# A change to a kernel

A Trainium2 kernel in raw Bass. Each change is traced through the code before it is run; then its result is given, and at the end why.

## The inputs

From the reference program:

~~~python
kernel_name = 'mk_dlrm_tower_d1_rec_r8_42eb0e'
~~~

The reference program's inputs, by name, type and shape:

~~~text
dense_ctx: float32 [512, 16]
ids: int32 [512, 39]
tbl_0: float32 [125000, 16]
tbl_1: float32 [12500, 16]
tbl_2: float32 [1250, 16]
tbl_3: float32 [1000, 16]
tbl_4: float32 [1250, 16]
tbl_5: float32 [1000, 16]
tbl_6: float32 [125000, 16]
tbl_7: float32 [1250, 16]
tbl_8: float32 [1250, 16]
tbl_9: float32 [125000, 16]
tbl_10: float32 [125000, 16]
tbl_11: float32 [12500, 16]
tbl_12: float32 [1250, 16]
tbl_13: float32 [125000, 16]
tbl_14: float32 [1000, 16]
tbl_15: float32 [125000, 16]
tbl_16: float32 [1250, 16]
tbl_17: float32 [1000, 16]
tbl_18: float32 [1250, 16]
tbl_19: float32 [1250, 16]
tbl_20: float32 [1000, 16]
tbl_21: float32 [1250, 16]
tbl_22: float32 [1000, 16]
tbl_23: float32 [125000, 16]
tbl_24: float32 [125000, 16]
tbl_25: float32 [1250, 16]
tbl_26: float32 [1250, 16]
tbl_27: float32 [125000, 16]
tbl_28: float32 [1000, 16]
tbl_29: float32 [125000, 16]
tbl_30: float32 [1250, 16]
tbl_31: float32 [1000, 16]
tbl_32: float32 [1250, 16]
tbl_33: float32 [1000, 16]
tbl_34: float32 [1250, 16]
tbl_35: float32 [125000, 16]
tbl_36: float32 [125000, 16]
tbl_37: float32 [1250, 16]
tbl_38: float32 [1250, 16]
W_top1: float32 [272, 512]
b_top1: float32 [512]
W_top2: float32 [512, 256]
b_top2: float32 [256]
W_top3: float32 [256, 1]
L0_rec_W0: float32 [1, 1521, 128]
L0_rec_W1: float32 [1, 4992, 128]
~~~

## The kernel

This version passes the check below. Parts that the changes do not touch are left out, as marked.

~~~python
from contextlib import ExitStack
import concourse.bass as bass
from concourse import mybir
F32 = mybir.dt.float32
BF16 = mybir.dt.bfloat16
F16 = mybir.dt.float16
F32R = mybir.dt.float32r
I32 = mybir.dt.int32
U8 = mybir.dt.uint8
ACT = mybir.ActivationFunctionType
ALU = mybir.AluOpType
B, M, D = 512, 39, 16
H = 128
CH = 128
NCH = B // CH
BB = 32
NB = CH // BB
GB = 8
NG = BB // GB
COLS = BB * D
P3 = 3 * M
PAIRS = M * (M + 1) // 2
NT = -(-PAIRS // 128)
FULL = NT - 1
LEFT = PAIRS - 128 * FULL
ROWS = [128] * FULL + [96]
# ... lines 27 to 39 stand in the diff
VOCAB = [125000, 12500, 1250, 1000, 1250, 1000, 125000, 1250, 1250, 125000, 125000, 12500, 1250, 125000, 1000, 125000,
         1250, 1000, 1250, 1250, 1000, 1250, 1000, 125000, 125000, 1250, 1250, 125000, 1000, 125000, 1250, 1000, 1250,
         1000, 1250, 125000, 125000, 1250, 1250]
# ... lines 43 to 48 stand in the diff
        def sb(name, shape, dt=F32):
            return ctx.enter_context(nc.sbuf_tensor(name, shape, dt))
        def bank(name):
            return ctx.enter_context(nc.psum_tensor(name, [128, 512], F32))
        def sem(name):
            return ctx.enter_context(nc.semaphore(name))
        ids_sb = sb("ids_sb", [128, NCH * M], I32)
        pair_w = sb("pair_w", [128, NT, H])
# ... lines 57 to 62 stand in the diff
        wt2 = sb("wt2", [128, M1, F2])
        bt2 = sb("bt2", [128, M2])
        wt3 = sb("wt3", [128, M2])
        dense_sb = sb("dense_sb", [DENSE, B])
        idb = sb("idb", [128, 128], BF16)
# ... lines 68 to 74 stand in the diff
        with ExitStack() as early:
            def sb_early(name, shape, dt=F32):
                return early.enter_context(nc.sbuf_tensor(name, shape, dt))
            wa = sb_early("wa", [128, NT, H])
# ... lines 79 to 81 left out
            ids_h = sb_early("ids_h", [NS, B], F16)
            eye_f = sb_early("eye_f", [NS, NS])
            eye_h = sb_early("eye_h", [NS, NS], F16)
# ... lines 85 to 101 stand in the diff
        y_sb = sb("y_sb", [1, B])
        w1_sb = sb("w1_sb", [128, M, H])
        pair_bank = [bank("pair_bank0"), bank("pair_bank1")]
        turn_bank = bank("turn_bank")
        x1_bank = bank("x1_bank")
        x1_turn_bank = bank("x1_turn_bank")
        g_bank = [bank("g_bank0"), bank("g_bank1")]
        misc_bank = bank("misc_bank")
        h1_banks = ([turn_bank] * M1, [pair_bank[0], pair_bank[1], x1_bank, misc_bank])
        h2_banks = ([turn_bank] * M2, [turn_bank, g_bank[0]])
# ... lines 112 to 117 stand in the diff
        eye_in = sem("eye_in")
# ... lines 119 to 121 left out
        tab_in = [sem(f"tab_in{n}") for n in range(len(SETS))]
        small_ids_ok = sem("small_ids_ok")
        tab_hi = sem("tab_hi")
        tab_low = sem("tab_low")
        onehot_done = sem("onehot_done")
        looked_up = sem("looked_up")
        looked_ok = sem("looked_ok")
        low_ok = sem("low_ok")
# ... lines 130 to 135 stand in the diff
        split_left = sem("split_left")
        split_mid = sem("split_mid")
        split_done = sem("split_done")
        turned = sem("turned")
        x3_a = sem("x3_a")
        x3_b = sem("x3_b")
        pair_sel = sem("pair_sel")
        sq_done = sem("sq_done")
        hi_act = sem("hi_act")
        hi_dve = sem("hi_dve")
        lo_done = sem("lo_done")
        pair_w_sum = sem("pair_w_sum")
        touched = sem("touched")
        pair_w_done = sem("pair_w_done")
        pair_w_split = sem("pair_w_split")
        xs_ones = sem("xs_ones")
        xt_done = sem("xt_done")
        xs_hi_done = sem("xs_hi_done")
# ... lines 154 to 160 stand in the diff
        x1_done = sem("x1_done")
        g_mm = sem("g_mm")
# ... lines 163 to 173 left out
        def wait(eng, s, value):
            if value > 0:
# ... lines 176 to 181 stand in the diff
        def pieces(c):
# ... lines 183 to 192 stand in the diff
        block = ctx.enter_context(nc.Block())
        @block.sync
        def _(sp):
            def spread(k):
                sp.wait_ge(xs_lo_done, k + 1)
# ... lines 198 to 203 left out
            sp.dma_start(ids_i[:, :], small_ids).then_inc(ids_t_in, 16)
            sp.dma_start(eye_f[:, :], ident_f[0:NS, 0:NS]).then_inc(eye_in, 16)
            sp.dma_start(row_id[:, :, :], row_ids).then_inc(row_id_in, 16)
            for n, (f0, w, rows) in enumerate(SETS):
# ... lines 208 to 233 stand in the diff
        @block.gpsimd
# ... lines 235 to 241 stand in the diff
                        in_offset=bass.IndirectOffsetOnAxis(ap=ids_sb[:, c * M + f:c * M + f + 1], axis=0),
                    ).then_inc(gathered[c], 16)
        @block.tensor
        def _(pe):
            def turn(c, half, to):
                pe.wait_ge(split_first_done, pieces(c))
                pe.wait_ge(split_mid, pieces(c))
# ... lines 249 to 260 stand in the diff
                pe.matmul(pair_bank[n % 2][0:ROWS[t], :], sel[:, t, 0:ROWS[t]], block_rows(k),
                          start=True, stop=True).then_inc(pair_sel, 1)
            def turn_x(k):
                wait(pe, xs_lo_done, k)
                pe.wait_ge(x3_b, k // NB + 1)
                for g in range(NG):
# ... lines 267 to 286 stand in the diff
            def contract_d(k, g):
                if g == 0:
                    pe.wait_ge(x1_rounded, k + 1)
                    pe.wait_ge(xblk_done[k % 2], SPREAD * (k // 2 + 1))
                wait(pe, g_dve if g % 2 else g_act, 2 * k + g // 2)
# ... lines 292 to 302 stand in the diff
                    pe.wait_ge(g_dve, 2 * NB * (c + 1))
                    wait(pe, y_kept, c)
                for i in range(i0, i1):
                    mm = pe.matmul(turn_bank[:, 0:CH], w1_sb[:, i, :], g_sb[:, c % 2, i, :], start=(i == 0), stop=(i == M - 1))
                if i1 == M:
                    mm.then_inc(z2_mm, 1)
# ... lines 309 to 315 left out
            def mlp1(c):
                pe.wait_ge(z2_done, c + 1)
                for m in range(M1):
                    for part in range(3):
                        mm = h1_part(c, m, part)
                    mm.then_inc(h1_mm, 1)
# ... lines 322 to 337 left out
            def mlp3(c, last=False):
                if not last:
                    pe.wait_ge(h2_done, M2 * (c + 1))
                for q in range(M2):
                    if last:
                        pe.wait_ge(h2_done, M2 * c + q + 1)
# ... lines 344 to 379 stand in the diff
                               eye_h[:, f:f + 1].to_broadcast([NS, SP]), ids_h[:, 0:CH], start=True, stop=True)
# ... lines 381 to 393 stand in the diff
                for r in range(rows):
                    pe.wait_ge(onehot_done, sum(at[2] for at in SETS[:n]) + r + 1)
                    for f in range(w):
                        mm = pe.matmul(look_bank[n][:, f * 3 * D:(f + 1) * 3 * D], onehot[n][:, r, f, :],
# ... lines 398 to 426 stand in the diff
            mlp3(NCH - 2)
            pe.wait_ge(xs_lo_done, K)
# ... lines 429 to 434 left out
            mlp2(NCH - 1, True)
            mlp3(NCH - 1, True)
        @block.vector
# ... lines 438 to 445 stand in the diff
                x = emb[:, c * M * D + f0 * D:c * M * D + f1 * D]
                dve.tensor_tensor(rest[:, fields], x, upper(x), ALU.subtract).then_inc(split_left, 1)
            def split_lo(c, f0=0, f1=M):
# ... lines 449 to 455 stand in the diff
                dve.wait_ge(small_ids_ok, n + 1)
                for r in range(rows):
# ... lines 458 to 497 stand in the diff
                dve.tensor_tensor(xs[:, k % 2, 1, :, 0:M], x_turned, xs[:, k % 2, 0, :, 0:M],
                                  ALU.subtract).then_inc(xs_lo_done, 1)
# ... lines 500 to 506 stand in the diff
                dve.tensor_copy(g_cols(k, g), g_bank[g % 2][:, 0:GC].rearrange("p (b i) -> p i b", b=GB)).then_inc(g_dve, 1)
            def relu1(c, last=False):
                for m in range(M1):
# ... lines 510 to 538 stand in the diff
                           0.0).then_inc(xblk_zero, 1)
# ... lines 540 to 542 left out
            dve.tensor_scalar(xs[:, :, 0, :, M], xs[:, :, 0, :, M].bitcast(F32), 1.0, None, ALU.add).then_inc(xs_ones, 1)
# ... lines 544 to 575 stand in the diff
            take_x1_lo(K - 1)
            keep_g(K - 1, 1)
            keep_g(K - 1, 3)
            relu1(NCH - 1, True)
        @block.scalar
        def _(act):
            def keep_turned(c):
                act.wait_ge(turned, 2 * c + 2)
                act.activation(x3[:, c % 2, :, D // 2:D, :].rearrange("p g d b -> p d g b"),
# ... lines 585 to 626 stand in the diff
                x_turned = misc_bank[:, 0:NG * MO].rearrange("p (g i) -> p g i", g=NG)[:, :, 0:M]
                act.activation(xs[:, k % 2, 0, :, 0:M], x_turned, ACT.Copy).then_inc(xs_hi_done, 1)
            def keep_g(k, g):
                act.wait_ge(g_mm, NG * k + g + 1)
                act.activation(g_cols(k, g), g_bank[g % 2][:, 0:GC].rearrange("p (b i) -> p i b", b=GB),
                               ACT.Copy).then_inc(g_act, 1)
            def keep_z2(c):
                act.wait_ge(z2_mm, c + 1)
                act.activation(z2[:, :], turn_bank[:, 0:CH], ACT.Copy).then_inc(z2_done, 1)
            def relu2(c, last=False):
                for m in range(M2):
                    act.wait_ge(h2_mm, M2 * c + (m + 1 if last else M2))
                    act.activation(h2[:, m, :], h2_banks[last][m][:, m * CH:(m + 1) * CH], ACT.Relu,
                                   bias=bt2[:, m:m + 1]).then_inc(h2_done, 1)
# ... lines 641 to 674 stand in the diff
                    act.wait_ge(id_spread, bank + 1)
                    cols = slice(bank * 4 * CH, min((bank + 1) * 4, NS) * CH)
                    last = act.activation(small_ids_h[:, cols], id_bank[bank][0:SP, 0:cols.stop - cols.start], ACT.Copy)
                last.then_inc(small_ids_ok, 1)
            def keep_table(n):
                act.wait_ge(tab_in[n], 32)
                f, r = SETS[n][1:]
                act.activation(tab_parts[n][:, :, :, 0, :].rearrange("p f r d -> p (f r) d"),
                               upper(tab[n][:, :, :, :].rearrange("p f r d -> p (f r d)")).rearrange("p (n d) -> p n d", d=D),
# ... lines 684 to 694 stand in the diff
            act.activation(ids_h[:, :], ids_i[:, :], ACT.Copy).then_inc(ids_t_ok, 1)
# ... lines 696 to 700 left out
# ... lines 701 to 722 stand in the diff
            keep_x1h(K - 1)
            keep_g(K - 2, 2)
            keep_x1(K - 1)
            keep_y(NCH - 2)
            keep_g(K - 1, 0)
            keep_g(K - 1, 2)
            keep_z2(NCH - 1)
# ... lines 730 to 751 left out
    for n, (_, _, rows) in enumerate(SETS):
# ... lines 753 to 756 left out
    at = np.array(ORDER)
# ... lines 758 to 774 left out
    w1 = give("w1", x["L0_rec_W1"][0].reshape(M, H, H)[ORDER].reshape(M * H, H))
    w_top1 = give("w_top1", x["W_top1"][:2 * H])
    w_dense = give("w_dense", x["W_top1"][2 * H:])
    b_top1 = give("b_top1", x["b_top1"].reshape(M1, 128).T)
    w_top2 = give("w_top2", x["W_top2"])
    b_top2 = give("b_top2", x["b_top2"].reshape(M2, 128).T)
    w_top3 = give("w_top3", x["W_top3"].reshape(M2, 128).T)
    dense_t = give("dense_t", x["dense_ctx"].T)
    ident_f = give("ident_f", np.eye(128, dtype=np.float32))
    ident_b = give("ident_b", np.eye(128, dtype=ml_dtypes.bfloat16))
# ... lines 785 to 789 left out
~~~

## The check

Each version is built for the chip and then run in the instruction-level simulator with its race detector on. The run must end, and the outputs must be finite and agree with the reference within bounds. A version can fail by a data race, a semaphore race, a deadlock, NaN or inf, wrong values, a read of memory that it has not written, or a refusal by the build. The simulator fills memory that was never written with NaN and refuses most reads of bytes that still belong to an earlier tile.

## Change 1, to the kernel above

~~~diff
--- before.py
+++ after.py
@@ -27,13 +27,16 @@
 DVE_ROUNDS = (1, 3, 5)
 ACT_TO = [n - sum(m < n for m in DVE_ROUNDS) for n in range(NT + 1)]
 DVE_TO = [n - ACT_TO[n] for n in range(NT + 1)]
-DVE_X1_AT = 2
 LAG = 2
+LAG1 = 4
 MO = M + 1
 GC = MO * GB
 SPREAD = 16 * GB
 K = NCH * NB
+TILES = NT * K
 RING = 4
+RING2 = 8
+HOT = 5
 DENSE, F1, F2 = 16, 512, 256
 M1, M2 = F1 // 128, F2 // 128
 SP = 125
@@ -43,6 +46,7 @@
 ORDER = [f for v in (1250, 1000) for f in range(M) if VOCAB[f] == v] + [f for f in range(M) if VOCAB[f] > 1250]
 SETS = [(0, 8, 10), (8, 8, 10), (16, 9, 8)]
 NS = 25
+LOOKED = (3, 1, 1, 0)
 def build_tower(nc, ids, tables, pair_w_a, pair_w_b, touches, select, w1, w_top1, w_dense, b_top1, w_top2, b_top2, w_top3,
                 dense_t, ident_b, ident_f, small_ids, row_ids, small_tables, y):
     with ExitStack() as ctx:
@@ -57,6 +61,12 @@
         pair_w_hi = sb("pair_w_hi", [128, NT, H], F32R)
         pair_w_lo = sb("pair_w_lo", [128, FULL, H], F32R)
         sel = sb("sel", [P3, NT, 128], BF16)
+        later_ids = sb("later_ids", [SP, NCH - 2, 8, CH], F16)
+        row_id = sb("row_id", [SP, len(SETS), 10])
+        tab_parts0 = sb("tab_parts0", [SP, 8, 10, 3, D], BF16)
+        later_hot = sb("later_hot", [SP, HOT, 8, CH], BF16)
+        later_looked = sb("later_looked", [128, 8, 3, D])
+        later_low = sb("later_low", [128, 8 * D], I32)
         wt1 = sb("wt1", [128, 2, F1])
         wtd = sb("wtd", [DENSE, F1])
         bt1 = sb("bt1", [128, M1])
@@ -68,7 +78,7 @@
         idf = sb("idf", [128, 128])
         emb = sb("emb", [128, NCH * M * D])
         rest = sb("rest", [128, M * D])
-        parts = sb("parts", [128, 3, M, D], BF16)
+        parts = sb("parts", [128, D, 3, M], BF16)
         x3 = sb("x3", [P3, 2, NB * NG, D, GB], BF16)
         xs = sb("xs", [128, 2, 2, NG, MO], F32R)
         xblk = sb("xblk", [128, 2, 2, NG, GB, MO], F32R)
@@ -85,17 +95,16 @@
             small_ids_h = sb_early("small_ids_h", [SP, NS * CH], F16)
             looked = sb_early("looked", [128, NS, 3, D])
             low_word = sb_early("low_word", [128, NS * D], I32)
-            row_id = sb_early("row_id", [SP, len(SETS), 10])
             tab = [sb_early(f"tab{n}", [SP, w, rows, D]) for n, (_, w, rows) in enumerate(SETS)]
-            tab_parts = [sb_early(f"tab_parts{n}", [SP, w, rows, 3, D], BF16) for n, (_, w, rows) in enumerate(SETS)]
+            tab_parts = [tab_parts0] + [sb_early(f"tab_parts{n}", [SP, *SETS[n][1:], 3, D], BF16) for n in (1, 2)]
             onehot = [sb_early(f"onehot{n}", [SP, rows, w, CH], BF16) for n, (_, w, rows) in enumerate(SETS)]
         prod = sb("prod", [128, RING, COLS])
-        prod_hi = sb("prod_hi", [128, 2, NT, COLS], F32R)
-        prod_lo = sb("prod_lo", [128, 2, FULL, COLS], F32R)
+        prod_hi = sb("prod_hi", [128, RING2, COLS], F32R)
+        prod_lo = sb("prod_lo", [128, RING2, COLS], F32R)
         g_sb = sb("g_sb", [128, 2, MO, CH])
         x1h = sb("x1h", [H, COLS])
-        x1_hi = sb("x1_hi", [128, 2, NG * H], F32R)
-        x1_lo = sb("x1_lo", [128, 2, NG * H], F32R)
+        x1_hi = sb("x1_hi", [128, NG * H], F32R)
+        x1_lo = sb("x1_lo", [128, NG * H], F32R)
         z2 = sb("z2", [128, CH])
         h1 = sb("h1", [128, M1, CH])
         h2 = sb("h2", [128, M2, CH])
@@ -112,6 +121,7 @@
         y_bank = (turn_bank, g_bank[1])
         look_bank = [turn_bank, x1_bank, g_bank[1]]
         id_bank = look_bank + [misc_bank, pair_bank[0], pair_bank[1], g_bank[0]]
+        later_id_bank = [misc_bank, pair_bank[0], turn_bank, pair_bank[1]]
         ids_in = sem("ids_in")
         pair_w_in = sem("pair_w_in")
         row_id_in = sem("row_id_in")
@@ -130,6 +140,7 @@
         words_done = sem("words_done")
         small_in = sem("small_in")
         w1_in = sem("w1_in")
+        idf_in = sem("idf_in")
         mlp_in = sem("mlp_in")
         gathered = [sem(f"gathered{c}") for c in range(NCH)]
         split_first_done = sem("split_first_done")
@@ -154,7 +165,11 @@
         xs_lo_done = sem("xs_lo_done")
         xblk_zero = sem("xblk_zero")
         xblk_done = [sem("xblk_done0"), sem("xblk_done1")]
-        x1_mm = sem("x1_mm")
+        l1_done = sem("l1_done")
+        later_spread = sem("later_spread")
+        later_ids_ok = sem("later_ids_ok")
+        later_hot_done = sem("later_hot_done")
+        later_row = sem("later_row")
         x1_kept = sem("x1_kept")
         x1_turned = sem("x1_turned")
         x1_rounded = sem("x1_rounded")
@@ -176,6 +191,8 @@
                 eng.wait_ge(s, value)
         def upper(ap):
             return ap.bitcast(BF16).rearrange("p (n two) -> p n two", two=2)[:, :, 1]
+        def by_d(ap):
+            return ap.rearrange("p (i d) -> p d i", d=D)
         def low_bytes(ap):
             return ap.rearrange("p f r d -> p (f r d)").bitcast(U8).rearrange(
                 "p (n d four) -> p n four d", d=D, four=4)[:, :, 0:2, :]
@@ -183,10 +200,18 @@
             return c + 2
         def id_banks(n):
             return -(-(SETS[n][0] + SETS[n][1]) // 4)
+        def first_gathered(c):
+            return (0, 8, 16, NS)[LOOKED[c]]
+        def lookups(c):
+            return sum(LOOKED[:c + 1])
         def gathers(c):
-            return 16 * (M if c else M - NS)
+            return 16 * (M - first_gathered(c))
         def block_rows(k):
             return x3[:, k // NB % 2, k % NB * NG:(k % NB + 1) * NG, :, :].rearrange("p g d b -> p (g d b)")
+        def hi(n):
+            return prod_hi[0:ROWS[n % NT], n % RING2, :]
+        def lo(n):
+            return prod_lo[:, n % RING2, :] if n % NT < FULL else prod_hi[32:64, n % RING2, :]
         def g_cols(k, g):
             b0 = (k % NB) * BB + g * GB
             return g_sb[:, k // NB % 2, :, b0:b0 + GB]
@@ -208,26 +233,33 @@
                 by_p = small_tables[n].rearrange("f (p r) d -> p f (r d)", p=SP)
                 for at in (slice(0, 112), slice(112, SP)):
                     sp.dma_start(tab[n][at, :, :, :], by_p[at]).then_inc(tab_in[n], 16)
+            sp.dma_start(idb[:, :], ident_b).then_inc(small_in, 16)
+            sp.wait_ge(onehot_done, 14)
             sp.dma_start(wa[:, :, :], pair_w_a).then_inc(pair_w_in, 16)
             sp.dma_start(wb[:, :, :], pair_w_b).then_inc(pair_w_in, 16)
             sp.dma_start(touch[:, :, :], touches).then_inc(pair_w_in, 16)
             sp.dma_start(sel[:, :, :], select).then_inc(small_in, 16)
-            sp.dma_start(idb[:, :], ident_b).then_inc(small_in, 16)
-            sp.dma_start(idf[:, :], ident_f).then_inc(small_in, 16)
-            sp.wait_ge(looked_up, len(SETS))
-            sp.dma_start(w1_sb[:, :, :], w1.rearrange("(i j) h -> j i h", i=M)).then_inc(w1_in, 16)
-            sp.dma_start(wt1[:, :, :], w_top1.rearrange("(k p) n -> p k n", p=128)).then_inc(mlp_in, 16)
-            sp.dma_start(wtd[:, :], w_dense).then_inc(mlp_in, 16)
-            sp.dma_start(bt1[:, :], b_top1).then_inc(mlp_in, 16)
-            sp.dma_start(wt2[:, :, :], w_top2.rearrange("(k p) n -> p k n", p=128)).then_inc(mlp_in, 16)
-            sp.dma_start(bt2[:, :], b_top2).then_inc(mlp_in, 16)
-            sp.dma_start(wt3[:, :], w_top3).then_inc(mlp_in, 16)
-            sp.dma_start(dense_sb[:, :], dense_t).then_inc(mlp_in, 16)
+            sp.wait_ge(gathered[0], gathers(0))
+            sp.dma_start(idf[:, :], ident_f).then_inc(idf_in, 16)
             sp.wait_ge(xs_ones, 1)
             for k in range(K):
                 if k < 2:
                     sp.wait_ge(xblk_zero, 2 + k)
                 spread(k)
+                if k == 0:
+                    sp.wait_ge(touched, 1)
+                    sp.wait_ge(looked_up, len(SETS))
+                    sp.wait_ge(pair_w_sum, 1)
+                    sp.dma_start(w1_sb[:, :, :], w1.rearrange("(i j) h -> j i h", i=M)).then_inc(w1_in, 16)
+                if k == 1:
+                    sp.dma_start(wt1[:, :, :], w_top1.rearrange("(k p) n -> p k n", p=128)).then_inc(mlp_in, 16)
+                    sp.dma_start(wtd[:, :], w_dense).then_inc(mlp_in, 16)
+                    sp.dma_start(bt1[:, :], b_top1).then_inc(mlp_in, 16)
+                if k == 2:
+                    sp.dma_start(wt2[:, :, :], w_top2.rearrange("(k p) n -> p k n", p=128)).then_inc(mlp_in, 16)
+                    sp.dma_start(bt2[:, :], b_top2).then_inc(mlp_in, 16)
+                    sp.dma_start(wt3[:, :], w_top3).then_inc(mlp_in, 16)
+                    sp.dma_start(dense_sb[:, :], dense_t).then_inc(mlp_in, 16)
             sp.wait_ge(y_kept, NCH)
             sp.dma_start(y, y_sb[:, :]).then_inc(y_out, 16)
             sp.wait_ge(y_out, 16)
@@ -235,7 +267,7 @@
         def _(pool):
             pool.wait_ge(ids_in, 16)
             for c in range(NCH):
-                for f in range(0 if c else NS, M):
+                for f in range(first_gathered(c), M):
                     at = (c * M + f) * D
                     pool.indirect_dma_start(
                         out=emb[:, at:at + D], out_offset=None, in_=tables[f],
@@ -249,12 +281,12 @@
                 pe.wait_ge(split_done, pieces(c))
                 out = to[0:P3, :].bitcast(BF16).rearrange("p (d b) -> p d b", b=CH)
                 for d in range(D // 2):
-                    mm = pe.transpose(out[:, d, :], parts[:, :, :, half * D // 2 + d].rearrange("b q i -> b (q i)"),
+                    mm = pe.transpose(out[:, d, :], parts[:, half * D // 2 + d, :, :].rearrange("b q i -> b (q i)"),
                                       idb[:, :])
                 mm.then_inc(turned, 1)
-            def select_pair(k, t):
-                n = NT * k + t
-                if t == 0 and k % NB == 0:
+            def select_pair(n):
+                k, t = divmod(n, NT)
+                if n % (NT * NB) == 0:
                     pe.wait_ge(x3_a, k // NB + 1)
                     pe.wait_ge(x3_b, k // NB + 1)
                 wait(pe, sq_done, n - 1)
@@ -267,20 +299,23 @@
                     mm = pe.matmul(misc_bank[:, g * MO:g * MO + M], block_rows(k)[:, g * H:(g + 1) * H],
                                    sel[:, 0, 0:M], start=True, stop=True)
                 mm.then_inc(xt_done, 1)
-            def layer1(k, t):
-                pe.wait_ge(lo_done, NT * k + t + 1)
+            def layer1(n):
+                k, t = divmod(n, NT)
+                pe.wait_ge(lo_done, n + 1)
                 if t == 0:
                     wait(pe, x1_kept, k)
                 p = slice(0, ROWS[t])
-                mm = pe.matmul(x1_bank[:, :], pair_w_hi[p, t, :], prod_hi[p, k % 2, t, :], start=(t == 0), stop=(t == FULL))
+                mm = pe.matmul(x1_bank[:, :], pair_w_hi[p, t, :], hi(n), start=(t == 0), stop=(t == FULL))
                 if t < FULL:
-                    pe.matmul(x1_bank[:, :], pair_w_hi[p, t, :], prod_lo[p, k % 2, t, :], start=False, stop=False)
-                    pe.matmul(x1_bank[:, :], pair_w_lo[p, t, :], prod_hi[p, k % 2, t, :], start=False, stop=False)
-                else:
-                    mm.then_inc(x1_mm, 1)
+                    pe.matmul(x1_bank[:, :], pair_w_hi[p, t, :], lo(n), start=False, stop=False)
+                    mm = pe.matmul(x1_bank[:, :], pair_w_lo[p, t, :], hi(n), start=False, stop=False)
+                mm.then_inc(l1_done, 1)
             def turn_x1(k):
                 pe.wait_ge(x1_kept, k + 1)
                 wait(pe, x1_done, 2 * k)
+                c, j = divmod(k, NB)
+                if j == 0 and c + 1 < NCH and LOOKED[c + 1]:
+                    pe.wait_ge(looked_ok, lookups(c + 1))
                 for g in range(NG):
                     mm = pe.transpose(x1_turn_bank[:, g * H:(g + 1) * H], x1h[:, g * 128:(g + 1) * 128], idf[:, :])
                 mm.then_inc(x1_turned, 1)
@@ -292,11 +327,18 @@
                 out = g_bank[g % 2][:, 0:GC]
                 units = slice(g * H, (g + 1) * H)
                 b_hi, b_lo = (xblk[:, k % 2, q, g, :, :].rearrange("p b i -> p (b i)") for q in range(2))
-                pe.matmul(out, x1_hi[:, k % 2, units], b_hi, start=True, stop=False)
-                pe.matmul(out, x1_hi[:, k % 2, units], b_lo, start=False, stop=False)
+                pe.matmul(out, x1_hi[:, units], b_hi, start=True, stop=False)
+                pe.matmul(out, x1_hi[:, units], b_lo, start=False, stop=False)
                 if g % (NG // 2) == 0:
                     pe.wait_ge(x1_done, 2 * k + g // (NG // 2) + 1)
-                pe.matmul(out, x1_lo[:, k % 2, units], b_hi, start=False, stop=True).then_inc(g_mm, 1)
+                pe.matmul(out, x1_lo[:, units], b_hi, start=False, stop=True).then_inc(g_mm, 1)
+            def look_up_later(c, r0, r1):
+                for r in range(r0, r1):
+                    pe.wait_ge(later_hot_done, 10 * (c - 1) + r + 1)
+                    for f in range(8):
+                        mm = pe.matmul(x1_turn_bank[:, f * 3 * D:(f + 1) * 3 * D], later_hot[:, r % HOT, f, :],
+                                       tab_parts0[:, f, r, :, :], start=(r == 0 and f == 0), stop=(r == 9 and f == 7))
+                    mm.then_inc(later_row, 1)
             def layer2(c, i0, i1):
                 if i0 == 0:
                     pe.wait_ge(g_act, 2 * NB * (c + 1))
@@ -344,36 +386,46 @@
                     mm = pe.matmul(y_bank[last][0:1, 0:CH], wt3[:, q:q + 1], h2[:, q, :], start=(q == 0),
                                    stop=(q == M2 - 1))
                 mm.then_inc(y_mm, 1)
-            def period(k):
-                c, j = k // NB, k % NB
-                for t in range(NT):
-                    if k < K:
-                        select_pair(k, t)
-                    layer1(k - 1, t)
-                    if t == 0 and k >= 2:
-                        turn_x1(k - 2)
-                    if t >= NT - NG and k >= 2:
-                        contract_d(k - 2, t - (NT - NG))
-                    if j == 2 and c >= 1:
-                        layer2(c - 1, 3 * t, 3 * t + 3)
-                    if j == 3 and c >= 1 and t < 6:
-                        layer2(c - 1, 21 + 3 * t, 24 + 3 * t)
-                    if j == 3 and c + 1 < NCH and t == 2:
-                        wait(pe, xs_lo_done, k)
-                        turn(c + 1, 0, misc_bank)
-                    if j == 3 and c + 1 < NCH and t == 4:
-                        pe.wait_ge(x3_a, c + 2)
-                        turn(c + 1, 1, misc_bank)
-                    if j == 0 and c >= 2 and t == 2:
-                        mlp1(c - 2)
-                    if j == 0 and c >= 2 and t == 6:
-                        mlp2(c - 2)
-                    if j == 1 and c >= 2 and t == 1:
-                        mlp3(c - 2)
-                    if t == 0 and j == 3 and k < K:
-                        turn_x(k)
-                if j != 3 and k < K:
-                    turn_x(k)
+            def step(n):
+                c, j, t = n // (NT * NB), n // NT % NB, n % NT
+                m = n - LAG1
+                k, u = divmod(m, NT)
+                if u == 0 and k >= 2:
+                    contract_d(k - 2, 2)
+                if n < TILES:
+                    select_pair(n)
+                if u == 0 and k >= 2:
+                    contract_d(k - 2, 3)
+                if m >= 0:
+                    layer1(m)
+                if t == 0 and n < TILES:
+                    turn_x(n // NT)
+                if u == 0 and k >= 1:
+                    turn_x1(k - 1)
+                if u >= 5 and k >= 1:
+                    contract_d(k - 1, u - 5)
+                if n >= TILES:
+                    return
+                if j == 1 and t < 3 and c + 1 < NCH and LOOKED[c + 1]:
+                    if t == 0:
+                        wait(pe, x1_done, 2 * NB * c)
+                    look_up_later(c + 1, (0, 5, 7)[t], (5, 7, 10)[t])
+                if j == 2 and c >= 1:
+                    layer2(c - 1, 3 * t, 3 * t + 3)
+                if j == 3 and c >= 1 and t < 6:
+                    layer2(c - 1, 21 + 3 * t, 24 + 3 * t)
+                if j == 3 and c + 1 < NCH and t == 2:
+                    pe.wait_ge(xs_lo_done, n // NT + 1)
+                    turn(c + 1, 0, misc_bank)
+                if j == 3 and c + 1 < NCH and t == 4:
+                    pe.wait_ge(x3_a, c + 2)
+                    turn(c + 1, 1, misc_bank)
+                if j == 0 and c >= 2 and t == 2:
+                    mlp1(c - 2)
+                if j == 0 and c >= 2 and t == 6:
+                    mlp2(c - 2)
+                if j == 1 and c >= 2 and t == 3:
+                    mlp3(c - 2)
             pe.wait_ge(ids_t_ok, 2)
             for f in range(NS):
                 mm = pe.matmul(id_bank[f // 4][0:SP, f % 4 * CH:(f % 4 + 1) * CH],
@@ -381,13 +433,6 @@
                 if f % 4 == 3 or f == NS - 1:
                     mm.then_inc(id_spread, 1)
             for n, (f0, w, rows) in enumerate(SETS):
-                if n == len(SETS) - 1:
-                    pe.wait_ge(pair_w_in, 48)
-                    for w_pair in (wa, wb):
-                        for t in range(NT):
-                            mm = pe.matmul(x1_turn_bank[0:M, 0:H], touch[0:ROWS[t], t, :], w_pair[0:ROWS[t], t, :],
-                                           start=(w_pair is wa and t == 0), stop=(w_pair is wb and t == NT - 1))
-                    mm.then_inc(touched, 1)
                 pe.wait_ge(tab_hi, n + 1)
                 pe.wait_ge(tab_low, n + 1)
                 pe.wait_ge(small_ids_ok, n + 1)
@@ -398,29 +443,41 @@
                                        tab_parts[n][:, f, r, :, :], start=(r == 0 and f == 0),
                                        stop=(r == rows - 1 and f == w - 1))
                 mm.then_inc(looked_up, 1)
-            pe.wait_ge(small_in, 48)
+            pe.wait_ge(small_ids_ok, len(SETS))
+            pe.wait_ge(looked_ok, 1)
+            for e in range(2 * (NCH - 2)):
+                for f in range(4):
+                    mm = pe.matmul(later_id_bank[e][0:SP, f * CH:(f + 1) * CH],
+                                   eye_h[:, e % 2 * 4 + f:e % 2 * 4 + f + 1].to_broadcast([NS, SP]),
+                                   ids_h[:, (e // 2 + 1) * CH:(e // 2 + 2) * CH], start=True, stop=True)
+                mm.then_inc(later_spread, 1)
+            pe.wait_ge(pair_w_in, 48)
+            for w_pair in (wa, wb):
+                for t in range(NT):
+                    mm = pe.matmul(x1_turn_bank[0:M, 0:H], touch[0:ROWS[t], t, :], w_pair[0:ROWS[t], t, :],
+                                   start=(w_pair is wa and t == 0), stop=(w_pair is wb and t == NT - 1))
+            mm.then_inc(touched, 1)
+            pe.wait_ge(small_in, 32)
             pe.wait_ge(looked_ok, len(SETS))
+            pe.wait_ge(later_ids_ok, 2 * (NCH - 2))
             turn(0, 0, turn_bank)
             turn(0, 1, misc_bank)
-            for t in range(NT):
-                select_pair(0, t)
-            turn_x(0)
+            for n in range(LAG1):
+                step(n)
             pe.wait_ge(pair_w_split, 2)
-            for k in range(1, NB):
-                period(k)
+            pe.wait_ge(idf_in, 16)
+            for n in range(LAG1, NB * NT):
+                step(n)
             pe.wait_ge(w1_in, 16)
             pe.wait_ge(mlp_in, 16 * 7)
-            for k in range(NB, K):
-                period(k)
-            turn_x1(K - 2)
-            for t in range(NT):
-                layer1(K - 1, t)
-                if t == 1:
-                    mlp1(NCH - 2)
-                if t in (3, 4):
-                    contract_d(K - 2, t - 3)
-                if t == 5:
-                    mlp2(NCH - 2)
+            for n in range(NB * NT, TILES):
+                step(n)
+            step(TILES)
+            mlp1(NCH - 2)
+            step(TILES + 1)
+            step(TILES + 2)
+            mlp2(NCH - 2)
+            step(TILES + 3)
             contract_d(K - 2, 2)
             contract_d(K - 2, 3)
             turn_x1(K - 1)
@@ -438,8 +495,8 @@
         def _(dve):
             def split_rest(c, f0=0, f1=M):
                 fields = slice(f0 * D, f1 * D)
-                if c == 0:
-                    dve.wait_ge(words_done, len(SETS) - (f1 < M))
+                if LOOKED[c]:
+                    dve.wait_ge(words_done, lookups(c) - (f1 < M))
                 if f1 == M:
                     dve.wait_ge(gathered[c], gathers(c))
                 wait(dve, split_mid, pieces(c - 1) if c else 0)
@@ -449,7 +506,7 @@
                 fields = slice(f0 * D, f1 * D)
                 dve.wait_ge(split_left, pieces(c) - (f1 < M))
                 wait(dve, turned, 2 * c)
-                dve.tensor_tensor(parts[:, 2, f0:f1, :].rearrange("b i d -> b (i d)"), rest[:, fields], upper(rest[:, fields]),
+                dve.tensor_tensor(parts[:, :, 2, f0:f1], by_d(rest[:, fields]), by_d(upper(rest[:, fields])),
                                   ALU.subtract).then_inc(split_done, 1)
             def one_hot(n):
                 f0, w, rows = SETS[n]
@@ -458,40 +515,50 @@
                     dve.tensor_scalar(onehot[n][:, r, :, :].rearrange("p w b -> p (w b)"),
                                       small_ids_h[:, f0 * CH:(f0 + w) * CH], row_id[:, n, r:r + 1], None,
                                       ALU.is_equal).then_inc(onehot_done, 1)
-            def words(n):
+            def words(n, c=0):
                 f0, w, _ = SETS[n]
-                dve.wait_ge(looked_ok, n + 1)
-                low = low_word[:, f0 * D:(f0 + w) * D]
-                dve.scalar_tensor_tensor(low.rearrange("b (f d) -> b f d", d=D), looked[:, f0:f0 + w, 2, :], 256.0,
-                                         looked[:, f0:f0 + w, 1, :], ALU.mult, ALU.add).then_inc(low_ok, 1)
-                dve.wait_ge(low_ok, n + 1)
-                dve.tensor_tensor(emb[:, f0 * D:(f0 + w) * D].bitcast(I32).rearrange("b (f d) -> b f d", d=D),
-                                  looked[:, f0:f0 + w, 0, :].bitcast(I32), low.rearrange("b (f d) -> b f d", d=D),
+                done = lookups(c - 1) + n + 1 if c else n + 1
+                dve.wait_ge(looked_ok, done)
+                low, words_in = (later_low[:, :], later_looked) if c else (low_word[:, f0 * D:(f0 + w) * D],
+                                                                           looked[:, f0:f0 + w, :, :])
+                dve.scalar_tensor_tensor(low.rearrange("b (f d) -> b f d", d=D), words_in[:, :, 2, :], 256.0,
+                                         words_in[:, :, 1, :], ALU.mult, ALU.add).then_inc(low_ok, 1)
+                dve.wait_ge(low_ok, done)
+                at = (c * M + f0) * D
+                dve.tensor_tensor(emb[:, at:at + w * D].bitcast(I32).rearrange("b (f d) -> b f d", d=D),
+                                  words_in[:, :, 0, :].bitcast(I32), low.rearrange("b (f d) -> b f d", d=D),
                                   ALU.bitwise_or).then_inc(words_done, 1)
             def keep_turned(c, to):
                 dve.wait_ge(turned, 2 * c + 1)
                 dve.tensor_copy(x3[:, c % 2, :, 0:D // 2, :].rearrange("p g d b -> p d g b"),
                                 to[0:P3, :].bitcast(BF16).rearrange("p (d g b) -> p d g b", g=NB * NG, b=GB)).then_inc(x3_a, 1)
-            def round_hi(k, t):
-                dve.wait_ge(sq_done, NT * k + t + 1)
-                wait(dve, x1_mm, k - 1)
-                dve.tensor_copy(prod_hi[0:ROWS[t], k % 2, t, :], prod[0:ROWS[t], (NT * k + t) % RING, :]).then_inc(hi_dve, 1)
-            def take_lo(k, t):
+            def later_one_hot(c, r0, r1):
+                wait(dve, later_ids_ok, 2 * c)
+                for r in range(r0, r1):
+                    wait(dve, later_row, 10 * (c - 1) + r + 1 - HOT)
+                    dve.tensor_scalar(later_hot[:, r % HOT, :, :].rearrange("p w b -> p (w b)"),
+                                      later_ids[:, c - 1, :, :].rearrange("p w b -> p (w b)"), row_id[:, 0, r:r + 1], None,
+                                      ALU.is_equal).then_inc(later_hot_done, 1)
+            def round_hi(n):
+                k, t = divmod(n, NT)
+                dve.wait_ge(sq_done, n + 1)
+                wait(dve, l1_done, n + 1 - RING2)
+                dve.tensor_copy(hi(n), prod[0:ROWS[t], n % RING, :]).then_inc(hi_dve, 1)
+            def take_lo(n):
+                k, t = divmod(n, NT)
                 if t in DVE_ROUNDS:
                     dve.wait_ge(hi_dve, len(DVE_ROUNDS) * k + DVE_TO[t + 1])
                 else:
                     dve.wait_ge(hi_act, (NT - len(DVE_ROUNDS)) * k + ACT_TO[t + 1])
-                wait(dve, x1_mm, k - 1)
+                wait(dve, l1_done, n + 1 - RING2)
                 rows = slice(0, 128) if t < FULL else slice(32, 64)
-                dve.tensor_tensor(prod_lo[:, k % 2, t, :] if t < FULL else prod_hi[rows, k % 2, t, :], prod[rows, (NT * k + t) % RING, :],
-                                  prod_hi[rows, k % 2, t, :], ALU.subtract).then_inc(lo_done, 1)
-            def tiles(k, n0, n1):
-                for n in range(n0, n1):
-                    if k < K:
-                        if n - 1 in DVE_ROUNDS:
-                            round_hi(k, n - 1)
-                        if n >= LAG:
-                            take_lo(k, n - LAG)
+                dve.tensor_tensor(lo(n), prod[rows, n % RING, :], prod_hi[rows, n % RING2, :],
+                                  ALU.subtract).then_inc(lo_done, 1)
+            def tile(n):
+                if n < TILES + 1 and (n - 1) % NT in DVE_ROUNDS:
+                    round_hi(n - 1)
+                if LAG <= n < TILES + LAG:
+                    take_lo(n - LAG)
             def take_xs_lo(k):
                 dve.wait_ge(xs_hi_done, k + 1)
                 x_turned = misc_bank[:, 0:NG * MO].rearrange("p (g i) -> p g i", g=NG)[:, :, 0:M]
@@ -500,7 +567,7 @@
             def take_x1_lo(k):
                 dve.wait_ge(x1_rounded, k + 1)
                 for half in (slice(0, NG // 2 * H), slice(NG // 2 * H, NG * H)):
-                    dve.tensor_tensor(x1_lo[:, k % 2, half], x1_turn_bank[:, half], x1_hi[:, k % 2, half],
+                    dve.tensor_tensor(x1_lo[:, half], x1_turn_bank[:, half], x1_hi[:, half],
                                       ALU.subtract).then_inc(x1_done, 1)
             def keep_g(k, g):
                 dve.wait_ge(g_mm, NG * k + g + 1)
@@ -510,29 +577,34 @@
                     dve.wait_ge(h1_mm, M1 * c + (m + 1 if last else M1))
                     dve.tensor_scalar(h1[:, m, :], h1_banks[last][m][:, m * CH:(m + 1) * CH], bt1[:, m:m + 1], 0.0,
                                       ALU.add, ALU.max).then_inc(h1_done, 1)
-            def period(k):
-                c, j = k // NB, k % NB
-                tiles(k, 0, DVE_X1_AT)
-                if k >= 2:
-                    take_x1_lo(k - 2)
-                if j == 3 and c + 1 < NCH:
+            def step(n):
+                c, j, t = n // (NT * NB), n // NT % NB, n % NT
+                k = n // NT
+                splits = j == 3 and c + 1 < NCH
+                looks = c + 1 < NCH and LOOKED[c + 1]
+                if t == 1 and splits:
                     take_xs_lo(k)
                     split_lo(c + 1)
-                tiles(k, DVE_X1_AT, 4)
-                if j == 3 and c + 1 < NCH:
+                tile(n)
+                if t == 2 and not splits:
+                    take_xs_lo(k)
+                if t == 4 and splits:
                     keep_turned(c + 1, misc_bank)
-                tiles(k, 4, 6)
-                if j == 0 and c >= 2:
+                if t == 4 and k >= 2:
+                    keep_g(k - 2, 1)
+                if t == 5 and k >= 2:
+                    keep_g(k - 2, 3)
+                if t == 6 and k >= 1:
+                    take_x1_lo(k - 1)
+                if looks and j == 0 and t >= 2:
+                    later_one_hot(c + 1, t - 2, t - 1)
+                if looks and j == 1 and t < 3:
+                    later_one_hot(c + 1, 5 + 2 * t, min(7 + 2 * t, 10))
+                if looks and j == 1 and t == 6:
+                    words(0, c + 1)
+                if j == 0 and c >= 2 and t == 5:
                     relu1(c - 2)
-                if k >= 2:
-                    keep_g(k - 2, 1)
-                tiles(k, 6, NT + 1)
-                if k >= 2:
-                    keep_g(k - 2, 3)
-                tiles(k, NT + 1, NT + LAG)
-                if j != 3 or c + 1 == NCH:
-                    take_xs_lo(k)
-                if j == 2 and c + 1 < NCH:
+                if j == 2 and t == 6 and c + 1 < NCH:
                     split_rest(c + 1)
             def zero_xblk(parity):
                 dve.memset(xblk[:, parity, :, :, :, :].rearrange("p q g b i -> p (q g b i)").bitcast(F32),
@@ -544,32 +616,33 @@
             dve.wait_ge(row_id_in, 16)
             for n in range(len(SETS)):
                 one_hot(n)
-            dve.wait_ge(pair_w_in, 48)
-            dve.tensor_tensor(pair_w[:, :, :], wa[:, :, :], wb[:, :, :], ALU.add).then_inc(pair_w_sum, 1)
-            dve.wait_ge(pair_w_sum, 1)
-            dve.wait_ge(touched, 1)
-            dve.tensor_tensor(pair_w[0:M, 0, :], pair_w[0:M, 0, :], x1_turn_bank[0:M, 0:H],
-                              ALU.subtract).then_inc(pair_w_done, 1)
             zero_xblk(1)
             words(0)
             words(1)
             split_rest(0, 0, SETS[2][0])
             split_lo(0, 0, SETS[2][0])
+            words(2)
+            dve.wait_ge(pair_w_in, 48)
+            dve.tensor_tensor(pair_w[:, :, :], wa[:, :, :], wb[:, :, :], ALU.add).then_inc(pair_w_sum, 1)
+            split_rest(0, SETS[2][0])
+            split_lo(0, SETS[2][0])
+            dve.wait_ge(pair_w_sum, 1)
+            dve.wait_ge(touched, 1)
+            dve.tensor_tensor(pair_w[0:M, 0, :], pair_w[0:M, 0, :], x1_turn_bank[0:M, 0:H],
+                              ALU.subtract).then_inc(pair_w_done, 1)
+            keep_turned(0, turn_bank)
             dve.wait_ge(pair_w_split, 1)
             dve.scalar_tensor_tensor(pair_w_lo[:, :, :], pair_w[:, 0:FULL, :], 0.5, pair_w_hi[:, 0:FULL, :], ALU.mult,
                                      ALU.subtract)
             dve.scalar_tensor_tensor(pair_w_hi[64:96, FULL, :], pair_w[64:96, FULL, :], 0.5, pair_w_hi[64:96, FULL, :],
                                      ALU.mult, ALU.subtract).then_inc(pair_w_split, 1)
-            words(2)
-            split_rest(0, SETS[2][0])
-            split_lo(0, SETS[2][0])
-            keep_turned(0, turn_bank)
-            for k in range(NB):
-                period(k)
+            for n in range(NB * NT):
+                step(n)
             dve.wait_ge(mlp_in, 16 * 7)
-            for k in range(NB, K):
-                period(k)
-            take_x1_lo(K - 2)
+            for n in range(NB * NT, TILES):
+                step(n)
+            tile(TILES)
+            tile(TILES + 1)
             relu1(NCH - 2)
             keep_g(K - 2, 1)
             keep_g(K - 2, 3)
@@ -585,42 +658,41 @@
                                misc_bank[0:P3, :].bitcast(BF16).rearrange("p (d g b) -> p d g b", g=NB * NG, b=GB),
                                ACT.Copy).then_inc(x3_b, 1)
             def split_first(c, f0=0, f1=M):
-                if c == 0:
-                    act.wait_ge(words_done, len(SETS) - (f1 < M))
+                if LOOKED[c]:
+                    act.wait_ge(words_done, lookups(c) - (f1 < M))
                 if f1 == M:
                     act.wait_ge(gathered[c], gathers(c))
                 wait(act, turned, 2 * c)
-                act.activation(parts[:, 0, f0:f1, :].rearrange("b i d -> b (i d)"),
-                               upper(emb[:, c * M * D + f0 * D:c * M * D + f1 * D]), ACT.Copy).then_inc(split_first_done, 1)
+                act.activation(parts[:, :, 0, f0:f1],
+                               by_d(upper(emb[:, c * M * D + f0 * D:c * M * D + f1 * D])), ACT.Copy).then_inc(split_first_done, 1)
             def split_second(c, f0=0, f1=M):
                 act.wait_ge(split_left, pieces(c) - (f1 < M))
                 wait(act, turned, 2 * c)
-                act.activation(parts[:, 1, f0:f1, :].rearrange("b i d -> b (i d)"),
-                               upper(rest[:, f0 * D:f1 * D]), ACT.Copy).then_inc(split_mid, 1)
-            def square(k, t):
-                n = NT * k + t
+                act.activation(parts[:, :, 1, f0:f1],
+                               by_d(upper(rest[:, f0 * D:f1 * D])), ACT.Copy).then_inc(split_mid, 1)
+            def square(n):
+                t = n % NT
                 act.wait_ge(pair_sel, n + 1)
                 wait(act, lo_done, n + 1 - RING)
                 act.activation(prod[0:ROWS[t], n % RING, :], pair_bank[n % 2][0:ROWS[t], :], ACT.Square).then_inc(sq_done, 1)
-            def round_hi(k, t):
-                act.wait_ge(sq_done, NT * k + t + 1)
-                wait(act, x1_mm, k - 1)
-                act.activation(prod_hi[0:ROWS[t], k % 2, t, :], prod[0:ROWS[t], (NT * k + t) % RING, :], ACT.Copy).then_inc(hi_act, 1)
-            def tiles(k, n0, n1):
-                for n in range(n0, n1):
-                    if k < K:
-                        if n < NT:
-                            square(k, n)
-                        if n >= 1 and n - 1 not in DVE_ROUNDS:
-                            round_hi(k, n - 1)
+            def round_hi(n):
+                act.wait_ge(sq_done, n + 1)
+                wait(act, l1_done, n + 1 - RING2)
+                act.activation(hi(n), prod[0:ROWS[n % NT], n % RING, :], ACT.Copy).then_inc(hi_act, 1)
+            def tile(n):
+                if n < TILES:
+                    square(n)
+                if n >= 1 and (n - 1) % NT not in DVE_ROUNDS:
+                    round_hi(n - 1)
             def keep_x1h(k):
-                act.wait_ge(x1_mm, k + 1)
+                act.wait_ge(l1_done, NT * (k + 1))
                 wait(act, x1_turned, k)
                 act.activation(x1h[:, :], x1_bank[:, :], ACT.Copy).then_inc(x1_kept, 1)
             def keep_x1(k):
                 act.wait_ge(x1_turned, k + 1)
-                wait(act, g_mm, NG * (k - 1))
-                act.activation(x1_hi[:, k % 2, :], x1_turn_bank[:, :], ACT.Copy).then_inc(x1_rounded, 1)
+                wait(act, g_mm, NG * k)
+                wait(act, x1_done, 2 * k)
+                act.activation(x1_hi[:, :], x1_turn_bank[:, :], ACT.Copy).then_inc(x1_rounded, 1)
             def round_xs(k):
                 act.wait_ge(xt_done, k + 1)
                 wait(act, xblk_done[k % 2], SPREAD * (k // 2))
@@ -641,34 +713,35 @@
             def keep_y(c, last=False):
                 act.wait_ge(y_mm, c + 1)
                 act.activation(y_sb[:, c * CH:(c + 1) * CH], y_bank[last][0:1, 0:CH], ACT.Copy).then_inc(y_kept, 1)
-            def period(k):
-                c, j = k // NB, k % NB
-                tiles(k, 0, 1)
-                if k >= 2:
-                    keep_x1(k - 2)
-                if j == 3 and c + 1 < NCH:
+            def step(n):
+                c, j, t = n // (NT * NB), n // NT % NB, n % NT
+                k = n // NT
+                splits = j == 3 and c + 1 < NCH
+                looks = c + 1 < NCH and LOOKED[c + 1]
+                if t == 0 and j == 0 and c >= 2:
+                    keep_z2(c - 2)
+                tile(n)
+                if t == 0:
                     round_xs(k)
-                    split_second(c + 1)
-                if j == 0 and c >= 2:
-                    keep_z2(c - 2)
-                if j == 1 and c >= 2:
+                    if splits:
+                        split_second(c + 1)
+                if t == 3 and k >= 1:
+                    keep_x1h(k - 1)
+                if t == 3 and k >= 2:
+                    keep_g(k - 2, 0)
+                if t == 3 and looks and j == 1:
+                    keep_looked_up(0, c + 1)
+                if t == 4 and k >= 2:
+                    keep_g(k - 2, 2)
+                if t == 5 and k >= 1:
+                    keep_x1(k - 1)
+                if t == 5 and splits:
+                    keep_turned(c + 1)
+                if t == 1 and j == 1 and c >= 2:
                     relu2(c - 2)
-                tiles(k, 1, 4)
-                if k >= 2:
-                    keep_g(k - 2, 0)
-                if j == 1 and c >= 2:
+                if t == 4 and j == 1 and c >= 2:
                     keep_y(c - 2)
-                tiles(k, 4, 6)
-                if j == 3 and c + 1 < NCH:
-                    keep_turned(c + 1)
-                if k >= 2:
-                    keep_g(k - 2, 2)
-                tiles(k, 6, 7)
-                keep_x1h(k - 1)
-                tiles(k, 7, NT + 1)
-                if j != 3 or c + 1 == NCH:
-                    round_xs(k)
-                if j == 2 and c + 1 < NCH:
+                if j == 2 and t == 6 and c + 1 < NCH:
                     split_first(c + 1)
             def keep_ids(n):
                 for bank in range(id_banks(n - 1) if n else 0, id_banks(n)):
@@ -684,11 +757,20 @@
                                ACT.Copy).then_inc(tab_hi, 1)
                 act.activation(tab_parts[n][:, :, :, 1:3, :].rearrange("p f r q d -> p (f r) q d"),
                                low_bytes(tab[n][:, :, :, :]), ACT.Copy).then_inc(tab_low, 1)
-            def keep_looked_up(n):
+            def keep_looked_up(n, c=0):
                 f0, w, _ = SETS[n]
-                act.wait_ge(looked_up, n + 1)
-                act.activation(looked[:, f0:f0 + w, :, :].rearrange("b f q d -> b (f q d)"),
-                               look_bank[n][:, 0:w * 3 * D], ACT.Copy).then_inc(looked_ok, 1)
+                if c:
+                    act.wait_ge(later_row, 10 * c)
+                else:
+                    act.wait_ge(looked_up, n + 1)
+                out = later_looked[:, :, :, :] if c else looked[:, f0:f0 + w, :, :]
+                act.activation(out.rearrange("b f q d -> b (f q d)"),
+                               (x1_turn_bank if c else look_bank[n])[:, 0:w * 3 * D], ACT.Copy).then_inc(looked_ok, 1)
+            def keep_later_ids():
+                for e in range(2 * (NCH - 2)):
+                    act.wait_ge(later_spread, e + 1)
+                    act.activation(later_ids[:, e // 2, e % 2 * 4:e % 2 * 4 + 4, :].rearrange("p w b -> p (w b)"),
+                                   later_id_bank[e][0:SP, :], ACT.Copy).then_inc(later_ids_ok, 1)
             act.wait_ge(eye_in, 16)
             act.activation(eye_h[:, :], eye_f[:, :], ACT.Copy).then_inc(ids_t_ok, 1)
             act.wait_ge(ids_t_in, 16)
@@ -701,22 +783,21 @@
             keep_looked_up(0)
             keep_table(2)
             keep_looked_up(1)
-            act.wait_ge(pair_w_done, 1)
-            act.activation(pair_w_hi[:, :, :], pair_w[:, :, :], ACT.Copy, scale=0.5).then_inc(pair_w_split, 1)
             split_first(0, 0, SETS[2][0])
             split_second(0, 0, SETS[2][0])
             keep_looked_up(2)
+            keep_later_ids()
             split_first(0, SETS[2][0])
             split_second(0, SETS[2][0])
+            act.wait_ge(pair_w_done, 1)
+            act.activation(pair_w_hi[:, :, :], pair_w[:, :, :], ACT.Copy, scale=0.5).then_inc(pair_w_split, 1)
             keep_turned(0)
-            tiles(0, 0, NT + 1)
-            round_xs(0)
-            for k in range(1, NB):
-                period(k)
+            for n in range(NB * NT):
+                step(n)
             act.wait_ge(mlp_in, 16 * 7)
-            for k in range(NB, K):
-                period(k)
-            keep_x1(K - 2)
+            for n in range(NB * NT, TILES):
+                step(n)
+            tile(TILES)
             keep_z2(NCH - 2)
             keep_g(K - 2, 0)
             relu2(NCH - 2)
~~~

### Trace

1. Hunks in order.
- Constants: LAG1=4, TILES=112, RING2=8, HOT=5, LOOKED=(3,1,1,0); DVE_X1_AT is removed.
- SBUF: later_ids, row_id, tab_parts0, later_hot, later_looked and later_low become permanent; parts becomes [128,D,3,M]; row_id and tab_parts[0] leave the early scope; prod_hi and prod_lo become 8-slot rings; x1_hi and x1_lo become single.
- later_id_bank, idf_in, l1_done (for x1_mm) and four later_* semaphores are added.
- Helpers by_d, first_gathered, lookups, gathers, hi, lo.
- SP: reordered loads, MLP weights after spreads 0 to 2.
- Pool: fewer gathers for chunks 1 and 2.
- PE, DVE, ACT: `period(k)` becomes `step(n)`; new lookups through x1_turn_bank; reordered prologue and tail.

2. Space. Additions: 4096+120+7680+10240+1536+512 = 24184 B. Savings: prod_hi 28672 to 16384, prod_lo 24576 to 16384, x1 pair 4096, together 24576. Permanent before the early scope is about 97392 B. The later group is 8192+32768+40960+2048+4096+512+2048+1024+2048+19968 = 113664, total 211056 against about 212,800. The early group, with wb, touch and ids_i shapes inferred because lines 79 to 81 are omitted, is about 113114, below the later group. The total shrinks by 392 B, so it fits.

3. Do later buffers overwrite live early ones? prod covers wa and wb; its first write follows ACT's `act.wait_ge(pair_w_done, 1)`, and DVE reached that after pair_w_sum and touched. prod_hi covers ids_h, eye_h, small_ids_h and looked: ACT has waited for later_spread 4 and words_done 3. The onehot region under g_sb and w1_sb is finished at looked_up 3, which SP waits for and PE order covers. Closed.

4. Prologue banks. later_id_bank is misc, pair0, turn, pair1. PE waits small_ids_ok 3 (all id banks copied) and looked_ok 1 (turn_bank copied). turn(0,·) and select_pair then follow later_ids_ok 4. `touched` uses x1_turn_bank alone. Circular wait? ACT reaches keep_looked_up(2) after split_second's first piece, which needs DVE words(0), words(1) and split_rest; DVE's words(2) comes after them. PE's touched precedes turn(0,0), and DVE's keep_turned follows pair_w_done. No cycle. small_in has exactly two loads, 32; idf_in is waited for before step 4, and turn_x1(0) is in step 11.

5. Ring of 8. round_hi(n) waits l1_done n-7, which is layer1(n-8), the last user of slot n%8. It is issued in step n+1, while PE does that layer in step n-4. take_lo has the same wait. For t=6, lo(n) is prod_hi[32:64] of the same slot and hi(n) reads 0:96, all written. prod slot n%4 is guarded by lo_done n-3. layer1(n-4) needs take_lo from DVE step n-2. l1_done is on each tile's last matmul. keep_x1h(k) waits 7(k+1), last 112. Closed.

6. Single x1_hi and x1_lo. turn_x1(k-1) is in PE step 7k+4, keep_x1(k-1) in ACT step 7k+5, take_x1_lo(k-1) in DVE step 7k+6, contract_d(k-1,0) and (·,1) in PE steps 7k+9 and 7k+10, and (·,2) and (·,3) in 7k+11. keep_x1(k) waits g_mm 4k and x1_done 2k, so all four contracts and the DVE reads precede the overwrite. DVE's x1_lo write follows x1_rounded and inherits that order. Can step 7k+4 hang? contract_d(k-2,2) needs g_act from ACT step 7k+3, fed by PE step 7k+2. contract_d(k-2,3) needs keep_g(k-2,1) in DVE step 7k+4, whose tile needs only square(7k+3). That is satisfied.

7. Later lookup, c=0. DVE makes rows 0 to 4 at j=0,t=2..6, rows 5,6 / 7,8 / 9 at j=1,t=0,1,2. Row 5 waits later_row 1 and PE issues rows 0 to 4 in step 7. Row 9 waits 5. For chunk 2, row 0 waits later_row 6, exactly the last user of slot 0. PE's later_hot_done thresholds are 1..10 and 11..20. Before chunk 2's lookup, `wait(pe, x1_done, 2 * NB * c)` is 8, covering turn_x1(3). turn_x1(0) and turn_x1(4) wait looked_ok 4 and 5; ACT copies in steps 10 and 38, one before PE needs it. The start flag is set once in the bank, and other f columns overwrite on cleared bits and then accumulate, as the Trainium skill's PSUM page states.

8. Who writes the lookup data? tab_parts0 is filled by keep_table(0), row_id by its DMA, and ids_h holds all 512 ids. words(0,1) waits looked_ok 4 and low_ok 4; words(0,2) waits 5 and 5. split_first and split_rest wait words_done 4 and 5. Reuse of later_looked is ordered since ACT waited words_done 4 in split_first(1). gathered totals are 224, 496, 496 and 624, each waited for in full, with disjoint emb columns.

9. Turns at j=3. round_xs at t=0, take_xs_lo and split_lo at t=1, turn half 0 at t=2 after xs_lo_done k+1, DVE copy at t=4, half 1 after x3_a c+2, ACT copy at t=5. The next turn_x waits x3_b. misc_bank never has two users at once. parts is written and read as (d,q,i), and by_d permutes inputs likewise; the transposed row order stays (q,i).

10. MLP and weights. layer2(c-1) at j=2 needs g_act and g_dve 8c, reached at j=1,t=4 and 5. z2, mlp1 (t=2), relu1 (t=5), mlp2 (t=6), relu2 (t=1), mlp3 (t=3), keep_y (t=4) follow in order. mlp_in 112 is issued after spread(2), which precedes step 28: contract_d(0,3) is in step 18. The remaining waits in spread are in lines left out.

11. Tail. step(112..115) does layer1(108..111) and contract_d(14,0) and (14,1). DVE tile(112), tile(113) give take_lo(110), (111). ACT keep_z2(2) precedes mlp1(2), relu1(2) precedes mlp2(2), and keep_g(14,0), keep_g(14,1) release (14,2) and (14,3). keep_x1h(15) needs l1_done 112, then turn_x1(15). The sequence drains.

12. No step left a fault. The riskiest new access is the lookup's use of x1_turn_bank between turns; `pe.wait_ge(looked_ok, lookups(c + 1))` together with the x1_done wait closes it. The forecast is a pass, with residual risk in the tight SBUF total and the dense cross-engine order.

Verdict before the run: it passes the check (chance of passing: 85 in 100).

### Result

The version passed the check. It also gave the right result on a Trainium2 chip.

## Why change 1 passed

A near version failed with a semaphore race:

~~~text
SemaphoreRace: SP (I-64) waits for semaphore $122 gathered0 >= 128, which can be met by Pool (I-250) (incremented it to 16), Pool (I-253) (incremented it to 32), Pool (I-256) (incremented it to 48), Pool (I-259) (incremented it to 64), Pool (I-262) (incremented it to 80), Pool (I-265) (incremented it to 96), Pool (I-268) (incremented it to 112), Pool (I-271) (incremented it to 128) and also by Pool (I-268) (incremented it to 112), Pool (I-271) (incremented it to 128), Pool (I-274) (incremented it to 144), Pool (I-277) (incremented it to 160), Pool (I-280) (incremented it to 176), Pool (I-283) (incremented it to 192), Pool (I-286) (incremented it to 208), Pool (I-289) (incremented it to 224): [cut]
~~~

From that version to this one:

~~~diff
--- before.py
+++ after.py
@@ -235,5 +235,5 @@
                     sp.dma_start(tab[n][at, :, :, :], by_p[at]).then_inc(tab_in[n], 16)
             sp.dma_start(idb[:, :], ident_b).then_inc(small_in, 16)
-            sp.wait_ge(gathered[0], 16 * 8)
+            sp.wait_ge(onehot_done, 14)
             sp.dma_start(wa[:, :, :], pair_w_a).then_inc(pair_w_in, 16)
             sp.dma_start(wb[:, :, :], pair_w_b).then_inc(pair_w_in, 16)
@@ -315,5 +315,5 @@
                 wait(pe, x1_done, 2 * k)
                 c, j = divmod(k, NB)
-                if j == 1 and c + 1 < NCH and LOOKED[c + 1]:
+                if j == 0 and c + 1 < NCH and LOOKED[c + 1]:
                     pe.wait_ge(looked_ok, lookups(c + 1))
                 for g in range(NG):
@@ -410,5 +410,5 @@
                     if t == 0:
                         wait(pe, x1_done, 2 * NB * c)
-                    look_up_later(c + 1, (0, 4, 7)[t], (4, 7, 10)[t])
+                    look_up_later(c + 1, (0, 5, 7)[t], (5, 7, 10)[t])
                 if j == 2 and c >= 1:
                     layer2(c - 1, 3 * t, 3 * t + 3)
@@ -599,6 +599,6 @@
                 if looks and j == 0 and t >= 2:
                     later_one_hot(c + 1, t - 2, t - 1)
-                if looks and j == 1 and t < 5:
-                    later_one_hot(c + 1, 5 + t, 6 + t)
+                if looks and j == 1 and t < 3:
+                    later_one_hot(c + 1, 5 + 2 * t, min(7 + 2 * t, 10))
                 if looks and j == 1 and t == 6:
                     words(0, c + 1)
@@ -644,6 +644,6 @@
             tile(TILES)
             tile(TILES + 1)
+            relu1(NCH - 2)
             keep_g(K - 2, 1)
-            relu1(NCH - 2)
             keep_g(K - 2, 3)
             take_x1_lo(K - 1)
@@ -800,8 +800,8 @@
             tile(TILES)
             keep_z2(NCH - 2)
+            keep_g(K - 2, 0)
+            relu2(NCH - 2)
             keep_x1h(K - 1)
-            keep_g(K - 2, 0)
             keep_g(K - 2, 2)
-            relu2(NCH - 2)
             keep_x1(K - 1)
             keep_y(NCH - 2)
~~~

The weak place is a wait on a count that several gathers raise. Chunk 0 issues M - NS = 14 indirect DMAs, each adding 16 to `gathered[0]`, 224 in all. The near version waited with `sp.wait_ge(gathered[0], 16 * 8)`, and its message shows 128 met by the first eight or by a set that includes later increments up to 224. The rule comes from the message. The DMA page gives the ground: nothing orders DMAs across the engines, so here a partial sum names no particular transfers.

The passing line, `sp.wait_ge(onehot_done, 14)`, paces the same loads on a counter raised only by the DVE's compares, 28 in a fixed sequence. The ScalarE/VectorE queues are strict FIFO by the skill pages, so 14 has one meaning. The remaining waits on `gathered` ask for the full `gathers(c)`: 224, 496, 496 and 624.

The guard on the writer of `x1_turn_bank`, `turn_x1`, also changed. In the near version it sat at `j == 1`, so nothing made `turn_x1(0)` in step 11 wait for ACT's copy of the lookup sums. The passing `if j == 0` makes `turn_x1(0)` wait for `looked_ok` 4 (chunk 1) and `turn_x1(4)` for 5 (chunk 2). That gap in the near version was not run: the message stops at the semaphore.

The trace in hindsight. The forecast was right. Step 8 decided the semaphore risk with "each waited for in full", and step 7 closed the shared bank. The replacement wait `onehot_done` 14 was never examined.

Step 6 is false in "whose tile needs only square(7k+3)". The DVE's `tile(7k+4)` also runs `take_lo(7k+2)`, which waits `hi_act` 4k+2 from ACT's step 7k+3, and both calls wait `l1_done`, at 7k-4 and 7k-5. These are met earlier, so the conclusion stands.

Step 2 inferred the shapes of `wb`, `touch` and `ids_i`, and step 10 left the waits in `spread` open. The pass settles the space total and shows that the run ends.

To carry over. When a wait is moved or retimed onto a semaphore raised by several gathers, check that each increment it does not count is ordered after the wait or after the increments it counts, as when its counter is raised by one in-order engine.
